# A change to a kernel

A Trainium2 kernel in Tile. Each change is traced through the code before it is run; then its result is given, and at the end why.

## The inputs

From the reference program:

~~~python
kernel_name = 'mk_sandwich_d1_jaxref_r4_adb6c4'
~~~

The reference program's inputs, by name, type and shape:

~~~text
L0_attn_hidden_states: float32 [4, 1024, 256]
L0_attn_attention_mask: float32 [4, 256]
L0_attn_rel_embeddings: float32 [128, 256]
L0_attn_Wq: float32 [256, 256]
L0_attn_bq: float32 [256]
L0_attn_Wk: float32 [256, 256]
L0_attn_bk: float32 [256]
L0_attn_Wv: float32 [256, 256]
L0_attn_bv: float32 [256]
L0_attn_Wo: float32 [256, 256]
L0_attn_bo: float32 [256]
L0_attn_ln_scale: float32 [256]
L0_attn_ln_bias: float32 [256]
L0_ffn_W1: float32 [8, 256, 1024]
L0_ffn_b1: float32 [8, 1024]
L0_ffn_W2: float32 [8, 1024, 256]
L0_ffn_b2: float32 [8, 256]
L0_ffn_Wr: float32 [256, 8]
L0_ffn_br: float32 [8]
~~~

## The kernel

This version passes the check below. Parts that the changes do not touch are left out, as marked.

~~~python
import math
from contextlib import ExitStack
import concourse.bass as bass
import concourse.tile as tile
from concourse import mybir
from concourse._compat import with_exitstack
F32 = mybir.dt.float32
AF = mybir.ActivationFunctionType
ALU = mybir.AluOpType
AX = mybir.AxisListType
PSUM = bass.MemoryType.PSUM
DRAM = bass.MemoryType.DRAM
P = 128
B, S, C = 4, 1024, 256
NH, D = 16, 16
HP = 32
NG = 4
GH = 4
NT = S // P
NTOK = B * S
SPAN = 64
E, FF = 8, 1024
NFC = FF // P
KC = C // P
W = 512
WIN = 3 * P
TW = 255
TC, TP = P, P
HI, LO = 55, 455
QB = 4
NQ = NT // QB
KM = 21
VW = 24
TB = P
NF = -(-((B - 1) * S - E * (TB - 1)) // TB)
NB = (NTOK + E * (TB - 1)) // TB
SLOTS = E * NTOK + NTOK
I32 = mybir.dt.int32
SCALE = 1.0 / math.sqrt(D * 3)
# ... lines 40 to 47 left out
):
# ... lines 49 to 51 left out
    const = ctx.enter_context(tc.tile_pool(name="const", bufs=1))
    small = ctx.enter_context(tc.tile_pool(name="small", bufs=4))
    ident = const.tile([P, P], F32, name="ident")
    nc.sync.dma_start(out=ident, in_=ident_d)
    half = const.tile([P, NT], F32, name="half")
    nc.gpsimd.memset(half, -0.5)
    hbm = ctx.enter_context(tc.tile_pool(name="hbm", bufs=1, space=DRAM))
    x1h = hbm.tile([NTOK + P, C], F32, name="x1h")
    x1a = hbm.tile([NTOK - S, C], F32, name="x1a")
    lists = hbm.tile([SLOTS, 1], I32, name="lists")
    b1h = hbm.tile([E, P, NFC], F32, name="b1h")
    dh = hbm.tile([E, C], F32, name="dh")
    rt = ctx.enter_context(tc.tile_pool(name="rt", bufs=1))
    def stats(agg, src):
        st = small.tile([P, 6], F32, name="st")
        nc.vector.bn_stats(out=st, in_=src)
        nc.vector.bn_aggr(out=agg, in_=st)
    def rsqrt(agg, n, eps):
        ve = small.tile([P, NT], F32, name="ve")
        rs = small.tile([P, NT], F32, name="rs")
        nc.vector.tensor_scalar(ve[:, :n], agg[:, :n, 1], eps, None, ALU.add)
        nc.gpsimd.tensor_tensor(rs[:, :n], ve[:, :n], half[:, :n], ALU.pow)
        return rs
    def normalize(dst, src, agg, rs, i):
        nc.vector.tensor_scalar(dst, src, agg[:, i, 0:1], rs[:, i : i + 1], ALU.subtract, ALU.mult)
    with ExitStack() as ax:
        wts = ax.enter_context(tc.tile_pool(name="wts", bufs=1))
        wq = wts.tile([P, KC, NG * P], F32, name="wq")
        wk = wts.tile([P, KC, NG * P], F32, name="wk")
        wv = wts.tile([P, KC, C], F32, name="wv")
        wo = wts.tile([P, KC, C], F32, name="wo")
        tab = wts.tile([P, NG, 2, TW + 1], F32, name="tab")
        bias = wts.tile([P, NG, 3], F32, name="bias")
        keep = wts.tile([P, 2], F32, name="keep")
        obb = wts.tile([P, 4, C], F32, name="obb")
        mask = wts.tile([P, 2, P], F32, name="mask")
        m4 = wts.tile([P, QB, P], F32, name="m4")
        p_u = ax.enter_context(tc.tile_pool(name="p_u", bufs=7, space=PSUM))
        p_v = ax.enter_context(tc.tile_pool(name="p_v", bufs=1, space=PSUM))
        xin = ax.enter_context(tc.tile_pool(name="xin", bufs=3))
        xts = ax.enter_context(tc.tile_pool(name="xts", bufs=1))
        dram = ax.enter_context(tc.tile_pool(name="dram", bufs=1, space=DRAM))
        xrh = dram.tile([NTOK, C], F32, name="xrh")
        shifts = [[dram.tile([P, GH, W], F32, name=f"shift{n}{m}") for m in range(2)] for n in range(3)]
        def unit():
            return p_u.tile([P, 512], F32, name="u")
        xT = {}
        begun = {}
        def load(b, t, pool=xin):
            xt = begun[b, t] = pool.tile([P, 2, C], F32, name="xt")
            nc.sync.dma_start(out=xt, in_=x_t[b][:, t : t + 2, :])
        def prep(b, t):
            xt = begun[b, t]
            agg = small.tile([P, NT, 2], F32, name="agg")
            for n in range(2):
                stats(agg[:, n, :], xt[:, n, :])
            begun[b, t] = xt, agg, rsqrt(agg, 2, 1e-5)
        def prep1(b, t):
            xt, agg, rs = begun[b, t]
            for n in range(2):
                normalize(xt[:, n, :], xt[:, n, :], agg, rs, n)
            begun[b, t] = xt
        def prep2(b, t):
            xt = begun.pop((b, t))
            if t == 0:
                xT[b] = xts.tile([P, KC, S], F32, name="xT")
# ... lines 118 to 127 left out
        wr = rt.tile([P, KC, E], F32, name="wr")
        brb = rt.tile([P, E], F32, name="brb")
        iota = rt.tile([P, E], F32, name="iota")
        ebase = rt.tile([P, E], F32, name="ebase")
        ones_m = rt.tile([P, P], F32, name="ones_m")
        before = rt.tile([P, P], F32, name="before")
        ids = rt.tile([P, B * NT], I32, name="ids")
        count = rt.tile([P, E], F32, name="count")
        rb = rt.tile([P, E * NFC], F32, name="rb")
        drow = rt.tile([E, C], F32, name="drow")
        dsum = rt.tile([P, C], F32, name="dsum")
        four = rt.tile([P, E], F32, name="four")
        num_e = rt.tile([P, E], F32, name="num_e")
        steps = rt.tile([P, B * NT], F32, name="steps")
        behind_t = rt.tile([P, B * NT], F32, name="behind_t")
        ahead_t = rt.tile([P, B * NT], F32, name="ahead_t")
        def route_setup(sp):
# ... lines 145 to 168 left out
            pad = sp.tile([P, SLOTS // P], I32, name="pad")
            nc.gpsimd.memset(pad, NTOK)
            nc.sync.dma_start(out=lists.rearrange("(p n) o -> p (n o)", p=P), in_=pad)
        def clear(sp):
            zero = sp.tile([P, GH, W - TW - P], F32, name="zero")
            nc.gpsimd.memset(zero, 0.0)
            for pair in shifts:
                for dt, c0 in zip(pair, (TC, TP)):
                    nc.sync.dma_start(out=dt[:, :, :c0], in_=zero[:, :, :c0])
                    nc.sync.dma_start(out=dt[:, :, c0 + TW :], in_=zero[:, :, : W - TW - c0])
            nc.sync.dma_start(out=x1h[NTOK:, :], in_=zero[:, :2, :P])
        def others_setup(sp):
            b1r = sp.tile([E * NFC, P], F32, name="b1r")
            nc.sync.dma_start(out=b1r, in_=b1_d.rearrange("e (f p) -> (e f) p", p=P))
            b2r = sp.tile([E, C], F32, name="b2r")
# ... lines 184 to 186 left out
            b1c = sp.tile([P, E * NFC], F32, name="b1c")
# ... lines 188 to 193 left out
        with tc.tile_pool(name="setup", bufs=1) as sp:
            relr = sp.tile([P, C], F32, name="relr")
            nc.sync.dma_start(out=relr, in_=rel_d)
            raw = sp.tile([P, 2, KC, C], F32, name="raw")
            nc.sync.dma_start(out=raw[:, 1], in_=wk_d.rearrange("(k p) c -> p k c", p=P))
            brow = sp.tile([1, 2, C], F32, name="brow")
            for n, d in enumerate((bq_d, bk_d)):
                nc.sync.dma_start(out=brow[:, n, :], in_=d.rearrange("(o c) -> o c", o=1))
            hot = sp.tile([P, 2, W], F32, name="hot")
            nc.sync.dma_start(out=hot[:, 0, :], in_=hotc_d)
            nc.sync.dma_start(out=hot[:, 1, :], in_=hotp_d)
            gmask = sp.tile([P, NG], F32, name="gmask")
            nc.sync.dma_start(out=gmask, in_=gmask_d)
            nc.sync.dma_start(out=raw[:, 0], in_=wq_d.rearrange("(k p) c -> p k c", p=P))
            for t in range(0, NT, 2):
                load(0, t, sp if t == 6 else xin)
            for n, d in enumerate((bo_d, lns_d, lnb_d, bv_d)):
                nc.sync.dma_start(out=obb[:, n, :], in_=d.partition_broadcast(P))
# ... lines 212 to 221 left out
            bpad = sp.tile([1, 2, NH, HP], F32, name="bpad")
# ... lines 223 to 226 left out
            bcol = sp.tile([P, 2, NG], F32, name="bcol")
# ... lines 228 to 235 left out
            row = sp.tile([P, 5], F32, name="row")
# ... lines 237 to 240 left out
            relT = sp.tile([P, KC, P], F32, name="relT")
# ... lines 242 to 245 left out
            posk = sp.tile([P, NG * P], F32, name="posk")
# ... lines 247 to 251 left out
            far = sp.tile([P, 2, NG, 2], F32, name="far")
            mix = sp.tile([P, 2, NG, P], F32, name="mix")
# ... lines 254 to 275 left out
            for n, w in enumerate((wq, wk)):
                for g in range(NG):
# ... lines 278 to 280 left out
                    wT = turned[n, g] = sp.tile([P, KC, P], F32, name="wT", bufs=2 * NG)
# ... lines 282 to 316 left out
        ctp = ax.enter_context(tc.tile_pool(name="ctp", bufs=1))
        two = ax.enter_context(tc.tile_pool(name="two", bufs=3))
        stg = ax.enter_context(tc.tile_pool(name="stg", bufs=1))
        blk_p = ax.enter_context(tc.tile_pool(name="blk", bufs=4))
        inner = ax.enter_context(ExitStack())
        qkp = inner.enter_context(tc.tile_pool(name="qkp", bufs=2))
        vp = inner.enter_context(tc.tile_pool(name="vp", bufs=NG + 1))
        ring = inner.enter_context(tc.tile_pool(name="ring", bufs=4))
        ptp = inner.enter_context(tc.tile_pool(name="ptp", bufs=2))
        pv = p_v.tile([P, 512], F32, name="pv")
        nc.vector.memset(pv, 0.0)
        proj = {}
        def project(n, what, t):
            b, g = divmod(n, NG)
            gs, ts = slice(g * P, (g + 1) * P), slice(t, t + 512)
            if (n, what) not in proj:
                for m in ("q",) if what == "q" else ("k", "k_hi"):
                    proj[n, m] = qkp.tile([P, S - 2 * P if m == "k_hi" else S], F32, name=m)
            w = wq if what == "q" else wk
            pm = unit()
            for kc in range(KC):
                nc.tensor.matmul(pm, lhsT=w[:, kc, gs], rhs=xT[b][:, kc, ts], start=(kc == 0), stop=(kc == KC - 1))
            if what == "q":
                nc.scalar.activation(proj[n, "q"][:, ts], pm, AF.Identity, bias=bias[:, g, 0:1], scale=SCALE)
            else:
                tl = min(t + 512, S - 2 * P)
                nc.scalar.activation(
# ... lines 344 to 347 left out
        def values(b, t):
            if t == 0:
                vals[b] = []
                for g in range(NG):
                    v = vp.tile([P, NT, GH, VW], F32, name="v")
                    nc.gpsimd.memset(v[:, :, :, D:], 0.0)
                    nc.gpsimd.memset(v[:, :, :, D : D + 1], 1.0)
                    vals[b].append(v)
            pm = unit()
            for j in range(2):
# ... lines 358 to 370 left out
        def tables(u):
# ... lines 372 to 382 left out
            st = stg.tile([P, GH, 2, TW + 1], F32, name="stage")
            for h in range(GH):
                nc.scalar.copy(st[:, h].rearrange("p m w -> p (m w)"), us[h][:, : 2 * (TW + 1)])
            en = small.tile([P, 2, GH], F32, name="ends")
# ... lines 387 to 390 left out
        def skewed(u, m):
            dt = shifts[u % 3][m]
            near[u, m] = nr = ring.tile([P, GH, WIN], F32, name=("qpos", "kpos")[m], bufs=(2, 4)[m])
            skew = bass.AP(tensor=dt.tensor, offset=dt.offset + P - 1, ap=[[GH * W - 1, P], [W, GH], [1, WIN]])
            nc.sync.dma_start(out=nr, in_=skew)
        def mend(u, m):
            if u % NT != (0, NT - 1)[m]:
                for h in range(GH):
                    w = near[u, m][:, h, (0, 2 * P)[m] : (P, 3 * P)[m]]
                    nc.vector.scalar_tensor_tensor(w, mask[:, m, :], ends[u][:, m, h : h + 1], w, ALU.mult, ALU.add)
        kept, most = {}, {}
        def runs(i):
# ... lines 403 to 405 left out
            if x0 + 4 > NT:
                xs.insert(0, (NT - 4, x0, True))
            else:
                xs.insert(0, (z, x0 + 4, False))
            lo, hi = min(x0, NT - 4), x0 + 4
            ys = []
            if lo > 0:
                ys.append((0, lo, True))
            if hi < NT:
                ys.append((hi, NT, False))
            return xs, ys
        banks = {}
        def turn_x(u):
            n, i = divmod(u, NT)
            a, z = max(i - 1, 0), min(i + 2, NT)
            us = banks["x", u] = [unit() for _ in range(GH)]
            for h in range(GH):
                for c in range(a, z):
                    at = (i - c + 1) * P
                    nc.tensor.matmul(
                        us[h][:, (c - a) * P : (c - a + 1) * P], lhsT=near[u - i + c, 1][:, h, at : at + P], rhs=ident,
                        start=(c == a), stop=False, is_transpose=True,
                    )
        def first_x(u):
# ... lines 430 to 432 left out
            xs, _ = runs(i)
            us = banks.pop(("x", u))
            for c0, c1, small_k in xs:
                for h in range(GH):
                    r = h * HP
                    at = 0 if c0 == a else nw
                    nc.tensor.matmul(
                        us[h][:, at : at + (c1 - c0) * P], lhsT=proj[n, "q"][r : r + HP, i * P : (i + 1) * P],
                        rhs=proj[n, "k_hi" if small_k else "k"][r : r + HP, c0 * P : c1 * P],
                        start=False, stop=(c0 == a),
                    )
            kept[u] = ring.tile([P, GH, WIN], F32, name="kept", bufs=5)
            most[u] = small.tile([P, GH, 3], F32, name="mx")
            banks["n", u] = us
        def near_x(u, h0, h1):
            n, i = divmod(u, NT)
            a, z = max(i - 1, 0), min(i + 2, NT)
            nw, w0 = (z - a) * P, (a - i + 1) * P
            us, sn, mx = banks["n", u], kept[u], most[u]
            for h in range(h0, h1):
                nc.vector.tensor_tensor_reduce(
                    out=sn[:, h, w0 : w0 + nw], in0=us[h][:, :nw], in1=near[u, 0][:, h, w0 : w0 + nw],
                    scale=1.0, scalar=-3.0e38, op0=ALU.add, op1=ALU.max, accum_out=mx[:, h, 0:1],
                )
                nc.vector.tensor_reduce(mx[:, h, 1:2], us[h][:, nw:], AX.X, ALU.max)
        def first_y(u):
            n, i = divmod(u, NT)
            a, z = max(i - 1, 0), min(i + 2, NT)
            nw, w0 = (z - a) * P, (a - i + 1) * P
            _, ys = runs(i)
            us = [unit() for _ in range(GH)]
            at = 0
            for c0, c1, small_k in ys:
                for h in range(GH):
                    r = h * HP
                    nc.tensor.matmul(
                        us[h][:, at : at + (c1 - c0) * P], lhsT=proj[n, "q"][r : r + HP, i * P : (i + 1) * P],
                        rhs=proj[n, "k_hi" if small_k else "k"][r : r + HP, c0 * P : c1 * P], start=True, stop=True,
                    )
                at += (c1 - c0) * P
            mx = most.pop(u)
            for h in range(GH):
                nc.vector.tensor_reduce(mx[:, h, 2:3], us[h], AX.X, ALU.max)
            nc.vector.tensor_reduce(m4[:, i % QB, KM - 1 :: HP], mx, AX.X, ALU.max, negate=True)
            for h in range(GH):
                w = kept[u][:, h, w0 : w0 + nw]
                j = h * HP + KM - 1
                nc.gpsimd.tensor_scalar(w, w, m4[:, i % QB, j : j + 1], 1.0, ALU.add, ALU.mult)
        def maxima(blk):
            pm = unit()
            for t in range(QB):
                nc.tensor.transpose(pm[:, t * P : (t + 1) * P], m4[:, t, :], ident)
            return pm
        def add_maxima(blk, pm):
            n, qb = divmod(blk, NQ)
            w = proj[n, "q"][:, qb * 512 : (qb + 1) * 512]
            nc.vector.tensor_tensor(w, w, pm, ALU.add)
        def turn_near(blk, c):
            n, qb = divmod(blk, NQ)
            t0 = qb * QB
            us = banks["s", blk, c] = [unit() for _ in range(GH)]
            a, z = max(c - 1, t0), min(c + 2, t0 + QB)
            for h in range(GH):
                for t in range(a, z):
                    at = (c - t + 1) * P
                    nc.tensor.matmul(
                        us[h][:, (t - t0) * P : (t - t0 + 1) * P], lhsT=kept[n * NT + t][:, h, at : at + P], rhs=ident,
                        start=(t == a), stop=False, is_transpose=True,
                    )
        def second(blk, c):
            n, qb = divmod(blk, NQ)
            t0 = qb * QB
            us = banks.pop(("s", blk, c))
            a, z = max(c - 1, t0), min(c + 2, t0 + QB)
            todo = []
            if a >= z:
                todo.append((t0, t0 + QB, t0 > c))
            else:
                if a > t0:
                    todo.append((t0, a, False))
                if z < t0 + QB:
                    todo.append((z, t0 + QB, True))
            for f0, f1, small_k in todo:
                for h in range(GH):
                    r = h * HP
                    nc.tensor.matmul(
                        us[h][:, (f0 - t0) * P : (f1 - t0) * P],
                        lhsT=proj[n, "k_hi" if small_k else "k"][r : r + HP, c * P : (c + 1) * P],
                        rhs=proj[n, "q"][r : r + HP, f0 * P : f1 * P], start=(a >= z), stop=True,
                    )
            pt = ptp.tile([P, GH, 512], F32, name="pt")
            for h in range(GH):
                nc.scalar.activation(pt[:, h, :], us[h], AF.Exp)
            return pt
        ctxs = {}
        def attend(blk, c, pt, first, last):
            n, qb = divmod(blk, NQ)
            b, g = divmod(n, NG)
            for h in range(GH):
                nc.tensor.matmul(
                    pv[h * HP : h * HP + VW, :], lhsT=vals[b][g][:, c, h, :], rhs=pt[:, h, :], start=first, stop=last
                )
            if not last:
                return
            sv = two.tile([P, 512], F32, name="sv")
            nc.scalar.copy(sv, pv)
            tails.append((blk, sv))
        tails = []
        def divide(blk, sv):
            n, qb = divmod(blk, NQ)
            b, g = divmod(n, NG)
            if b not in ctxs:
                ctxs[b] = ctp.tile([P, NT, C], F32, name="ctx")
            pm = unit()
            for t in range(QB):
                nc.tensor.transpose(pm[:, t * P : (t + 1) * P], sv[:, t * P : (t + 1) * P], ident)
            pw = pm.rearrange("p (t h e) -> p t h e", t=QB, e=HP)
            rc = small.tile([P, QB, GH], F32, name="rc")
            nc.vector.reciprocal(rc, pw[:, :, :, D])
            for t in range(QB):
                nc.vector.tensor_tensor(
                    ctxs[b][:, qb * QB + t, g * GH * D : (g + 1) * GH * D].rearrange("p (h e) -> p h e", e=D),
                    pw[:, t, :, :D], rc[:, t, :].unsqueeze(2).to_broadcast([P, GH, D]), ALU.mult,
                )
            if g == NG - 1:
                finish(b, qb)
        def others(e):
            w2 = []
            for n in range(2):
                w2.append(ctp.tile([P, NFC // 2, C], F32, name="w2", tag="o", bufs=2))
                nc.sync.dma_start(
                    out=w2[n], in_=w2_d[e, n * FF // 2 : (n + 1) * FF // 2].rearrange("(f p) c -> p f c", p=P)
                )
            lift = small.tile([P, NFC, HP], F32, name="lift", bufs=2)
            nc.vector.memset(lift, 0.0)
            nc.vector.tensor_copy(lift[:, :, :E], rb[:, e * NFC : (e + 1) * NFC].unsqueeze(2).to_broadcast([P, NFC, E]))
            nc.vector.memset(lift[:, :, e : e + 1], 0.0)
            begun[e] = w2, lift
        def others2(e):
            w2, lift = begun.pop(e)
            pm = unit()
            for f in range(NFC):
                r = f % 4 * HP
                nc.tensor.matmul(
                    pm[r : r + HP, :C], lhsT=lift[:, f, :], rhs=w2[f // 4][:, f % 4, :], start=(f < 4), stop=(f >= 4)
                )
            nc.vector.tensor_tensor(dsum, dsum, pm[:, :C], ALU.add)
            if e == E - 1:
                pm = unit()
                nc.tensor.matmul(pm[:E, :C], lhsT=four, rhs=dsum, start=True, stop=True)
                nc.vector.tensor_tensor(drow, drow, pm[:E, :C], ALU.add)
                nc.sync.dma_start(out=dh, in_=drow)
        queue = []
        def finish(b, hf):
            HT = NT // 2
            t_0 = hf * HT
            ctx_, o = ctxs[b], ctp.tile([P, HT, C], F32, name="o", bufs=2)
            agg = [small.tile([P, HT, 2], F32, name=f"agg{n}", bufs=2) for n in range(3)]
            rs, keep_ = {}, {}
            def turn(t):
                pm = unit()
                for n in range(2):
                    for k in range(KC):
                        at = (n * KC + k) * P
                        nc.tensor.transpose(pm[:, at : at + P], ctx_[:, t_0 + t + n, k * P : (k + 1) * P], ident)
                cT = two.tile([P, 512], F32, name="cT", tag="sv")
                nc.scalar.copy(cT, pm)
                xr = xin.tile([P, 2, C], F32, name="xr", tag="xt")
                r0 = (b * NT + t_0 + t) * P
                nc.sync.dma_start(out=xr, in_=xrh[r0 : r0 + 2 * P, :].rearrange("(t p) c -> p t c", p=P))
                keep_[t] = cT, xr
            def out_proj(t):
                cT, xr = keep_.pop(t)
                pm = unit()
                for n in range(2):
                    for k in range(KC):
                        nc.tensor.matmul(
                            pm[:, n * C : (n + 1) * C], lhsT=cT[:, (n * KC + k) * P : (n * KC + k + 1) * P],
                            rhs=wo[:, k, :], start=(k == 0), stop=(k == KC - 1),
                        )
                nc.vector.tensor_tensor(o[:, t : t + 2, :], pm.rearrange("p (t c) -> p t c", t=2), xr, ALU.add)
                for n in range(2):
                    stats(agg[0][:, t + n, :], o[:, t + n, :])
                if t == HT - 2:
                    rs[0] = rsqrt(agg[0], HT, 1e-7)
            def scale(t):
                for n in range(t, t + 2):
                    w = o[:, n, :]
                    nc.vector.scalar_tensor_tensor(w, w, agg[0][:, n, 0:1], obb[:, 1, :], ALU.subtract, ALU.mult)
                    nc.vector.scalar_tensor_tensor(w, w, rs[0][:, n : n + 1], obb[:, 2, :], ALU.mult, ALU.add)
            def scaled(t):
                for n in range(2):
                    stats(agg[1][:, t + n, :], o[:, t + n, :])
                if t == HT - 2:
                    rs[1] = rsqrt(agg[1], HT, 1e-5)
                xt = xin.tile([P, 2, C], F32, name="xt")
                nc.sync.dma_start(out=xt, in_=x_t[b][:, t_0 + t : t_0 + t + 2, :])
                keep_[t] = xt
            def residual(t):
                xt = keep_.pop(t)
                for n in range(2):
                    normalize(o[:, t + n, :], o[:, t + n, :], agg[1], rs[1], t + n)
                nc.gpsimd.tensor_tensor(o[:, t : t + 2, :], o[:, t : t + 2, :], xt, ALU.add)
                r0 = (b * NT + t_0 + t) * P
                for d in (x1h, x1a) if b < B - 1 else (x1h,):
                    nc.sync.dma_start(out=d[r0 : r0 + 2 * P, :].rearrange("(t p) c -> p t c", p=P), in_=o[:, t : t + 2, :])
            def again(t):
                for n in range(2):
                    stats(agg[2][:, t + n, :], o[:, t + n, :])
                if t == HT - 2:
                    rs[2] = rsqrt(agg[2], HT, 1e-5)
            lg = small.tile([P, HT, E], F32, name="lg", bufs=2)
            def logits0(t):
                xn = keep_[t] = two.tile([P, 2, C], F32, name="xn", tag="sv")
                for n in range(2):
                    normalize(xn[:, n, :], o[:, t + n, :], agg[2], rs[2], t + n)
            def logits(t):
                xn = keep_.pop(t)
                pm = unit()
                for n in range(2):
                    for k in range(KC):
                        at = (n * KC + k) * P
                        nc.tensor.transpose(pm[:, at : at + P], xn[:, n, k * P : (k + 1) * P], ident)
                x2 = two.tile([P, 512], F32, name="x2", tag="sv")
                nc.scalar.copy(x2, pm)
                keep_[t] = x2
            def logits2(t):
                x2 = keep_.pop(t)
                pl = unit()
                for n in range(2):
                    for k in range(KC):
                        at = (n * KC + k) * P
                        nc.tensor.matmul(
                            pl[:, n * E : (n + 1) * E], lhsT=x2[:, at : at + P], rhs=wr[:, k, :],
                            start=(k == 0), stop=(k == KC - 1),
                        )
                nc.vector.tensor_tensor(
                    lg[:, t : t + 2, :], pl[:, : 2 * E].rearrange("p (t e) -> p t e", t=2),
                    brb.unsqueeze(1).to_broadcast([P, 2, E]), ALU.add,
                )
            acc = small.tile([P, HT, E], F32, name="acc", bufs=2)
            def choose():
                mx = small.tile([P, HT], F32, name="big")
                nc.vector.tensor_reduce(mx, lg, AX.X, ALU.max)
                io = iota.unsqueeze(1).to_broadcast([P, HT, E])
                nc.vector.tensor_tensor(lg, lg, mx.unsqueeze(2).to_broadcast([P, HT, E]), ALU.is_equal)
                nc.vector.tensor_tensor(lg, lg, io, ALU.mult)
                ix = small.tile([P, HT], F32, name="ix")
                nc.vector.tensor_reduce(ix, lg, AX.X, ALU.min)
                nc.vector.tensor_tensor(lg, io, ix.unsqueeze(2).to_broadcast([P, HT, E]), ALU.is_equal)
                for t in range(HT):
                    nc.vector.tensor_copy(acc[:, t, :], count)
                    nc.vector.tensor_tensor(count, count, lg[:, t, :], ALU.add)
            def place():
                pm = unit()
                pk = pm[:, : HT * E]
                nc.tensor.matmul(pk, lhsT=before, rhs=lg.rearrange("p n e -> p (n e)"), start=True, stop=False)
                nc.tensor.matmul(pk, lhsT=ones_m, rhs=acc.rearrange("p n e -> p (n e)"), start=False, stop=True)
                nc.vector.tensor_tensor(
                    acc, pk.rearrange("p (n e) -> p n e", e=E), ebase.unsqueeze(1).to_broadcast([P, HT, E]), ALU.add
                )
                nc.vector.tensor_tensor(acc, acc, lg, ALU.mult)
                sl = small.tile([P, HT], F32, name="sl")
                nc.vector.tensor_reduce(sl, acc, AX.X, ALU.add)
                si = small.tile([P, HT], I32, name="si")
                nc.vector.tensor_copy(si, sl)
                keep_["si"] = si
            def scatter(t):
                nc.gpsimd.indirect_dma_start(
                    out=lists[:, :], out_offset=bass.IndirectOffsetOnAxis(ap=keep_["si"][:, t : t + 1], axis=0),
                    in_=ids[:, b * NT + t_0 + t : b * NT + t_0 + t + 1], in_offset=None,
                )
            pairs = range(0, HT, 2)
            for t in pairs:
                queue.append((turn, t))
                if t:
                    queue.append((out_proj, t - 2))
            queue.append((out_proj, HT - 2))
            for f in (scale, scaled, residual, again):
                for t in pairs:
                    queue.append((f, t))
            for t in pairs:
                queue.append((logits0, t))
                if t:
                    queue.append((logits2, t - 2))
                queue.append((logits, t))
            queue.append((logits2, HT - 2))
            queue.append((choose,))
            queue.append((place,))
            part = b - (B - 2) if hf and b >= B - 2 else None
            plan = [] if part is None else [(need, part), (spread, part), (slots, part)]
            for t in range(HT):
                queue.append((scatter, t))
                if plan:
                    queue.append(plan.pop(0))
            if part == 0:
                for j in range(NF):
                    queue.append((begin, j))
        NBS = (NF, NB - NF)
        sized, found = {}, {}
        def need(part):
            pm = unit()
            nc.tensor.matmul(pm[:, :E], lhsT=ones_m, rhs=count, start=True, stop=True)
            num = blk_p.tile([P, E], F32, name="num")
            nc.vector.tensor_copy(num, pm[:, :E])
            n = (B - 1) * NT if part == 0 else B * NT
            bound = ahead_t if part == 0 else behind_t
            over = blk_p.tile([P, E, B * NT], F32, name="over", bufs=1)
            nc.vector.tensor_tensor(
                over[:, :, :n], num.unsqueeze(2).to_broadcast([P, E, n]), bound[:, :n].unsqueeze(1).to_broadcast([P, E, n]),
                ALU.is_ge if part == 0 else ALU.is_gt,
            )
            each = blk_p.tile([P, E], F32, name="each")
            nc.vector.tensor_reduce(each, over[:, :, :n], AX.X, ALU.add)
            sized[part] = each
        def spread(part):
            each = sized[part]
            done = None
            if part:
                done = sized["done"]
                nc.vector.tensor_tensor(each, each, done, ALU.subtract)
            cum = blk_p.tile([P, E + 1], F32, name="cum")
            nc.vector.memset(cum, 0.0)
            for e in range(E):
                nc.vector.tensor_tensor(cum[:, e + 1 : e + 2], cum[:, e : e + 1], each[:, e : e + 1], ALU.add)
            if part == 0:
                nc.vector.tensor_scalar(cum, cum, float(NF), None, ALU.min)
                done = sized["done"] = blk_p.tile([P, E], F32, name="done", bufs=1)
                nc.vector.tensor_tensor(done, cum[:, 1:], cum[:, :E], ALU.subtract)
            base = blk_p.tile([P, E], F32, name="base")
            nc.vector.tensor_scalar(base, cum[:, :E], -float(TB), -float(E * NTOK), ALU.mult, ALU.add)
            nc.vector.tensor_tensor(base, base, ebase, ALU.add)
            if part:
                step = blk_p.tile([P, E], F32, name="step")
                nc.vector.tensor_scalar(step, done, float(TB), None, ALU.mult)
                nc.vector.tensor_tensor(base, base, step, ALU.add)
            sized[part] = cum, base
        def slots(part):
            cum, base = sized[part]
            n = NBS[part]
            hot = blk_p.tile([P, n, E + 1], F32, name="hot", bufs=1)
            nc.vector.tensor_tensor(
                hot, cum.unsqueeze(1).to_broadcast([P, n, E + 1]), steps[:, :n].unsqueeze(2).to_broadcast([P, n, E + 1]), ALU.is_le
            )
            one = blk_p.tile([P, n, E], F32, name="one", bufs=1)
            nc.vector.tensor_tensor(one, hot[:, :, :E], hot[:, :, 1:], ALU.subtract)
            at = hot[:, :, :E]
            nc.vector.tensor_tensor(
                at, base.unsqueeze(1).to_broadcast([P, n, E]), behind_t[:, :n].unsqueeze(2).to_broadcast([P, n, E]), ALU.add
            )
            nc.vector.tensor_tensor(at, at, one, ALU.mult)
            nc.vector.tensor_tensor(one, one, num_e.unsqueeze(1).to_broadcast([P, n, E]), ALU.mult)
            both = blk_p.tile([P, 2, n], F32, name="both", bufs=2)
            nc.vector.tensor_reduce(both[:, 0, :], at, AX.X, ALU.add)
            nc.vector.tensor_scalar(both[:, 0, :], both[:, 0, :], float(E * NTOK), None, ALU.add)
            nc.vector.tensor_reduce(both[:, 1, :], one, AX.X, ALU.add)
            res = blk_p.tile([P, 2, n], I32, name="res", bufs=2)
            nc.vector.tensor_copy(res, both)
            found[part] = both, res
        live = {}
        def begin(i):
            part, j = (0, i) if i < NF else (1, i - NF)
            both, res = found[part]
            at = nc.sync.value_load(res[0:1, 0, j : j + 1], min_val=0, max_val=E * NTOK)
            it = blk_p.tile([P, 1], I32, name="it", bufs=NF + 4)
            nc.sync.dma_start(out=it, in_=lists[bass.ds(at, TB), :])
            live[i] = {"it": it, "e": res[0:1, 1, j : j + 1]}
        def weights(i):
            v = live[i]
            e = bass.ds(nc.sync.value_load(v["e"], min_val=0, max_val=E - 1), 1)
            b1s = v["b1s"] = blk_p.tile([P, NFC], F32, name="b1s", bufs=6)
            nc.sync.dma_start(out=b1s, in_=b1h[e].rearrange("o p f -> (o p) f"))
            dr = v["dr"] = e_p[0].tile([P, C], F32, name="dr", bufs=4)
            nc.sync.dma_start(out=dr, in_=dh[e].to_broadcast([P, C]))
            w1 = v["w1"] = w_p[0].tile([P, KC, FF], F32, name="w1")
            nc.sync.dma_start(out=w1, in_=w1_d[e].rearrange("o (k p) f -> p (o k) f", p=P))
            w2 = v["w2"] = w_p[0].tile([P, NFC, C], F32, name="w2")
            nc.sync.dma_start(out=w2, in_=w2_d[e].rearrange("o (f p) c -> p (o f) c", p=P))
        def gather(i):
            v = live[i]
            x = v["x"] = e_p[0].tile([P, C], F32, name="x", bufs=7)
            nc.gpsimd.indirect_dma_start(
                out=x, out_offset=None, in_=x1a[:, :] if i < NF else x1h[:, :],
                in_offset=bass.IndirectOffsetOnAxis(ap=v["it"][:, 0:1], axis=0),
            )
        def measure(i):
            v = live[i]
            agg = small.tile([P, NT, 2], F32, name="agg")
            stats(agg[:, 0, :], v["x"])
            v["agg"] = agg, rsqrt(agg, 1, 1e-5)
        def center(i):
            v = live[i]
            xn = v["xn"] = e_p[0].tile([P, C], F32, name="xn", bufs=2)
            normalize(xn, v["x"], *v["agg"], 0)
        def turn_in(i):
            v = live[i]
            pm = unit()
            for k in range(KC):
                nc.tensor.transpose(pm[:, k * P : (k + 1) * P], v["xn"][:, k * P : (k + 1) * P], ident)
            x2T = v["x2T"] = e_p[0].tile([P, KC, TB], F32, name="x2T", bufs=2)
            nc.scalar.copy(x2T.rearrange("p k t -> p (k t)"), pm[:, :C])
        def layer1(i):
            v = live[i]
            h = v["h"] = e_p[0].tile([P, NFC, TB], F32, name="h", bufs=2)
            for f0 in range(0, NFC, 4):
                ph = unit()
                for j in range(4):
                    f = f0 + j
                    for kc in range(KC):
                        nc.tensor.matmul(
                            ph[:, j * TB : (j + 1) * TB], lhsT=v["w1"][:, kc, f * P : (f + 1) * P], rhs=v["x2T"][:, kc, :],
                            start=(kc == 0), stop=(kc == KC - 1),
                        )
                for j in range(4):
                    f = f0 + j
                    hp, b = ph[:, j * TB : (j + 1) * TB], v["b1s"][:, f : f + 1]
                    if j % 2 == 0:
                        nc.scalar.activation(h[:, f, :], hp, AF.Relu, bias=b)
                    else:
                        nc.vector.tensor_scalar(h[:, f, :], hp, b, 0.0, ALU.add, ALU.max)
        def layer2(i):
            v = live[i]
            py = unit()[:, :C]
            for f in range(NFC):
                nc.tensor.matmul(py, lhsT=v["h"][:, f, :], rhs=v["w2"][:, f, :], start=(f == 0), stop=(f == NFC - 1))
            agg = small.tile([P, NT, 2], F32, name="agg")
            ys = v["ys"] = e_p[0].tile([P, C], F32, name="ys", bufs=3)
            nc.vector.tensor_tensor(ys, py, v["dr"], ALU.add)
            stats(agg[:, 0, :], ys)
            v["agg"] = agg, rsqrt(agg, 1, 1e-5)
        def close(i):
            v = live.pop(i)
            y = e_p[0].tile([P, C], F32, name="y", bufs=4)
            normalize(y, v["ys"], *v["agg"], 0)
            nc.vector.tensor_tensor(y, y, v["x"], ALU.add)
            nc.gpsimd.indirect_dma_start(
                out=out_r, out_offset=bass.IndirectOffsetOnAxis(ap=v["it"][:, 0:1], axis=0),
                in_=y, in_offset=None, bounds_check=NTOK - 1, oob_is_err=False,
            )
        NU = B * NG * NT
        ORDER = {0: list(range(NT)), 1: [(3 + c) % NT for c in range(NT)]}
        pend = []
        def where(blk, m):
            return blk, ORDER[blk % NQ][m]
        def keys(blk, m):
            c = ORDER[blk % NQ][m]
            pend.append((blk, c, second(blk, c), m == 0, m == NT - 1))
        def sums(keep):
            if len(pend) > keep:
                attend(*pend.pop(0))
        def extras(u):
            n, i = divmod(u, NT)
            b, g = divmod(n, NG)
            if u >= NU:
                return
            if u % 3 == 1 and u // 3 < E:
                others(u // 3)
            if u % 3 == 0 and 1 <= u // 3 <= E:
                others2(u // 3 - 1)
            if g == 0 and i < 4 and b:
                values(b, 2 * i)
            if n + 1 < NU // NT:
                if i == 4:
                    project(n + 1, "q", 0)
                    project(n + 1, "k", 0)
                elif i == 5:
                    project(n + 1, "k", 512)
                elif i == 6:
                    project(n + 1, "q", 512)
                if g == NG - 1 and b + 1 < B and 1 <= i < 5:
                    prep2(b + 1, 2 * i - 2)
        def ahead(u, f, lag):
            n, i = divmod(u, NT)
            b, g = divmod(n, NG)
            if u < NU and g == NG - 1 and b + 1 < B and 0 <= i - lag < 4:
                f(b + 1, 2 * (i - lag))
        for what in ("q", "k"):
            for t in (0, 512):
                project(0, what, t)
        for u in range(3):
            tables(u)
            skewed(u, 1)
            if u < 2:
                skewed(u, 0)
            values(0, 2 * u)
        values(0, 6)
        for u, m in ((0, 1), (1, 1), (0, 0)):
            mend(u, m)
        def slot():
            if queue:
                f, *args = queue.pop(0)
                f(*args)
        for u in range(NU + QB):
            blk, s = u // QB - 1, u % QB
            one = u < NU
            two_ = blk >= 0
            if s == 0:
                slot()
                ahead(u, load, 0)
                if one:
                    turn_x(u)
                if one:
                    first_x(u)
                if two_:
                    pm = maxima(blk)
                if one:
                    near_x(u, 0, 2)
                if two_:
                    add_maxima(blk, pm)
                if one:
                    near_x(u, 2, GH)
                sums(0)
                if two_:
                    turn_near(*where(blk, 2 * s))
                if tails:
                    divide(*tails.pop(0))
                if two_:
                    keys(blk, 2 * s)
                if u + 2 < NU:
                    mend(u + 2, 1)
                ahead(u, prep, 0)
                slot()
                if u + 3 < NU:
                    tables(u + 3)
                    skewed(u + 3, 1)
                if 0 < u + 2 < NU:
                    skewed(u + 2, 0)
                sums(0)
                slot()
                if two_:
                    turn_near(*where(blk, 2 * s + 1))
                if two_:
                    keys(blk, 2 * s + 1)
                if not one:
                    slot()
                    slot()
                if u + 1 < NU:
                    mend(u + 1, 0)
                ahead(u, prep1, 1)
                if one:
                    first_y(u)
                extras(u)
            else:
                ahead(u, load, 0)
                if two_:
                    turn_near(*where(blk, 2 * s))
                if two_:
                    keys(blk, 2 * s)
                slot()
                if one:
                    turn_x(u)
                if one:
                    first_x(u)
                if one:
                    near_x(u, 0, GH)
                slot()
                if u + 2 < NU:
                    mend(u + 2, 1)
                sums(0)
                if u + 3 < NU:
                    tables(u + 3)
                    skewed(u + 3, 1)
                if 0 < u + 2 < NU:
                    skewed(u + 2, 0)
                if u + 1 < NU:
                    mend(u + 1, 0)
                if tails:
                    divide(*tails.pop(0))
                sums(0)
                if two_:
                    turn_near(*where(blk, 2 * s + 1))
                ahead(u, prep1, 1)
                if two_:
                    keys(blk, 2 * s + 1)
                if one:
                    first_y(u)
                slot()
                if not one:
                    slot()
                    slot()
                ahead(u, prep, 0)
                extras(u)
        while pend:
            sums(0)
        divide(*tails.pop(0))
        inner.close()
        w_p = [ax.enter_context(tc.tile_pool(name="w_p", bufs=3))]
        e_p = [ax.enter_context(tc.tile_pool(name="e_p", bufs=2))]
        started = []
        def start(i):
            for j in range(len(started), min(i + 1, NB)):
                if j >= NF:
                    if queue:
                        break
                    begin(j)
                gather(j)
                started.append(j)
        start(3)
        for i in range(2):
            weights(i)
        for i in range(2):
            measure(i)
        center(0)
        turn_in(0)
        for i in range(NB):
            if i + 1 < NB:
                center(i + 1)
            layer1(i)
            if i:
                close(i - 1)
            slot()
            if i + 2 < NB:
                while len(started) <= i + 2:
                    slot()
                    start(i + 4)
                weights(i + 2)
            if i + 1 < NB:
                turn_in(i + 1)
            slot()
            if i + 2 < NB:
                measure(i + 2)
            start(i + 4)
            layer2(i)
            slot()
            slot()
        close(NB - 1)
_INS = [
    "L0_attn_hidden_states", "L0_attn_rel_embeddings", "L0_attn_Wq", "L0_attn_bq", "L0_attn_Wk", "L0_attn_bk",
    "L0_attn_Wv", "L0_attn_bv", "L0_attn_Wo", "L0_attn_bo", "L0_attn_ln_scale", "L0_attn_ln_bias",
    "L0_ffn_W1", "L0_ffn_b1", "L0_ffn_W2", "L0_ffn_b2", "L0_ffn_Wr", "L0_ffn_br",
]
def _bucket(r):
    a = abs(r)
    if a <= 32:
        return 31 if a < 32 else 32
    n = math.ceil(round(math.log(a / 32) / math.log(127 / 32) * 31, 9)) + 32
    return n if r > 0 else -n
def _constants():
    import numpy as np
    clip = lambda n: min(max(n, 0), 2 * SPAN - 1)
    hotc = np.zeros((P, W), np.float32)
    hotp = np.zeros((P, W), np.float32)
    for s in range(W):
        hotc[clip(_bucket(255 - s) + SPAN), s] = 1.0
        hotp[clip(-_bucket(255 - s) + SPAN), s] = 1.0
    gmask = np.zeros((P, NG), np.float32)
    sel = np.zeros((P, P), np.float32)
    for g in range(4):
        gmask[g * HP : g * HP + D, g] = 1.0
        sel[g * HP + D, g * HP : (g + 1) * HP] = 1.0
    esel = np.zeros((E, E, P), np.float32)
    for e in range(E):
        esel[e, e, :] = 1.0
    iota = np.tile(np.arange(E, dtype=np.float32) - E, (P, 1))
    return {"ident": np.eye(P, dtype=np.float32), "hotc": hotc, "hotp": hotp, "gmask": gmask,
            "sel": sel, "esel": esel, "iota": iota}
def kernel(**inputs):
    import numpy as np
    import concourse.bacc as bacc
    from concourse.bass_utils import run_bass_kernel_spmd
    nc = bacc.Bacc("TRN2", target_bir_lowering=False, num_devices=1)
    given = {name: np.ascontiguousarray(inputs[name]) for name in _INS}
    given.update(_constants())
    arrays, args = {}, []
    for name, a in given.items():
        arrays[f"in_{name}_dram"] = a
        args.append(nc.dram_tensor(f"in_{name}_dram", a.shape, mybir.dt.from_np(a.dtype), kind="ExternalInput").ap())
    out = nc.dram_tensor("out_dram", (B, S, C), F32, kind="ExternalOutput").ap()
    with tile.TileContext(nc) as tc:
        tile_layer(tc, *args, out)
    r = run_bass_kernel_spmd(nc, [arrays], core_ids=[0])
    return r.results[0]["out_dram"]
~~~

## The check

Each version is built for the chip and then run in the instruction-level simulator with its race detector on. The run must end, and the outputs must be finite and agree with the reference within bounds. A version can fail by a data race, a semaphore race, a deadlock, NaN or inf, wrong values, a read of memory that it has not written, or a refusal by the build. The simulator fills memory that was never written with NaN and refuses most reads of bytes that still belong to an earlier tile. Tile gives a tile its slot at its first write; tiles of one tag take their slots in the order in which the code first writes them, while other ready work may be reordered; a deadlock over slots is found when the kernel is built.

## Change 1, to the kernel above

~~~diff
--- before.py
+++ after.py
@@ -697,6 +697,8 @@
                 si = small.tile([P, HT], I32, name="si")
                 nc.vector.tensor_copy(si, sl)
                 keep_["si"] = si
+            def rest():
+                pass
             def scatter(t):
                 nc.gpsimd.indirect_dma_start(
                     out=lists[:, :], out_offset=bass.IndirectOffsetOnAxis(ap=keep_["si"][:, t : t + 1], axis=0),
@@ -723,8 +725,8 @@
             plan = [] if part is None else [(need, part), (spread, part), (slots, part)]
             for t in range(HT):
                 queue.append((scatter, t))
-                if plan:
-                    queue.append(plan.pop(0))
+                for _ in range(2 if b < B - 1 else 4):
+                    queue.append(plan.pop(0) if plan else (rest,))
             if part == 0:
                 for j in range(NF):
                     queue.append((begin, j))
~~~

### Trace

1. Hunk by hunk.
 - First hunk: adds `def rest(): pass` in `finish`. It emits no instruction and touches no buffer, bank or semaphore.
 - Second hunk: after each `(scatter, t)`, two entries (b < 3) or four (b = 3) are queued, from `plan` while it lasts, then `(rest,)`. It moves `spread` and `slots` among the scatters and delays all later entries. No shape or index changes.

2. Python form. `f, *args = queue.pop(0)` on `(rest,)` gives an empty `args`, so `rest()` is legal. For part 0 the order becomes scatter 0, need, spread, scatter 1, slots, rest, and so on; for part 1 need, spread and slots all follow scatter 0. `need` reads `count`, last written in `choose`, which is queued earlier. None of the three reads `lists`. The plan has 3 entries against 8 or 16 places, so all are queued, before `begin`.

3. Queue lengths. HT = 4: 4 turn/out_proj, 8 of scale to again, 6 logits, choose, place make 20. Before: 24 per call, 27 or 44 with a plan. After: 32 for b < 3, plus NF begins for (2,1), and 40 for b = 3. NF = ceil(2056/128) = 17, NB = 5112//128 = 39, so (2,1) queues 49.

4. Is anything popped too late for its Python use? There are three slots per u below 128. `finish(b, qb)` comes in the divide at u = 32b+32+4qb. From 32 to 64 there are 96 slots for 64 entries. From 96 to 128 there are 96 for 32+49 = 81, so all 17 begins have run before u = 128 and `start(3)` finds `live[0..3]`.

5. The tail. At u = 128, 40 entries arrive; 4 slots follow there, then 5 each at 129 to 131, making 19. So 21 remain, and `finish(3,1)` brings 61. The expert loop pops 4 a trip: 60 by the end of i = 14, the last at the first slot of i = 15. Started tiles reach 17 at i = 12. At i = 15 `len(started) <= i + 2` is 17 <= 17, the queue is empty, and `start(19)` begins 17, 18, 19 with `found[1]` set. Gathers from `x1h` thus follow every `residual`. Live `x` tiles then are 15 to 19, five of seven; `it` has 21 slots.

6. Does the delay close a cycle on `ctx`, one slot in `ctp`? `ctxs[1]` is first written by the divide of blk 8 at u = 40. Its slot needs both `turn` calls of (0,1), which read `ctxs[0]`. The divides at 32 and 40 have 24 slots between them. Before, the turns were entries 25 and 26, already after that write; now they are 33 and 34, popped at u = 43 (32 entries are gone by the end of 42). The blocked write holds one `unit()` bank of seven and one `rc`; its `sv` is freed by the transposes. Does the work up to u = 43 fit six banks? The printed calls there take groups of four or one and consume a group before the next: turn_x through near_x, turn_near through keys, first_y. maxima adds one to four. The line allocating banks in `tables` is left out; its printed copies index `us[h]` for GH = 4. `turn` itself needs one bank, a `two` slot and an `xt` slot. None waits on ctx 1, so no cycle appears; the other ready work can advance to the turns. The divide of blk 9 is at u = 44, after them. The same holds at 72/75 and 104/107.

7. Shared tags in the new places. Tag "sv" has 3 slots: the queue holds at most two (cT pair, or x2 with xn), and no `slot()` lies between the `sv` copy and its divide. Tag "xt": batch 0's entries end by u = 53, before loads at 56. Tag "rs" has 4: rests follow scatters only, so each queue `rs` keeps its short span, one live; the expert loop holds two at most, giving three. `lg`, `acc` and `o` have two slots for entries run in order.

8. DRAM. `begin` still follows all scatters of (2,1), and `begin(17)` waits for the empty queue. Scatter and list reads keep their program order, and Tile generates the semaphores from it.

9. Weighing. The riskiest point is the longer wait of the `ctx` 1 write, closed by `queue.append((turn, t))` being reached at u = 43 without needing that write. The expert phase is closed by `if queue: break` with the draining `while`. A pass is forecast, with a small remainder for a slot deadlock.

Verdict before the run: it passes the check (chance of passing: 86 in 100).

### Result

The version deadlocked.

~~~text
DeadlockException: Deadlock detected!
Tile ctx_6464 (needed by I-6472, InstTensorTensor from kernel.py::553) is waiting for a slot of tag 'ctx' (without tag= or offset=, a tile's tag is its name) of pool 'ctp' (bufs=1); all of that tag's slots are held by ctx_1676.
Tile u_6562 (needed by I-6570, InstMatmult from kernel.py::498) is waiting for a slot of tag 'u' (without tag= or offset=, a tile's tag is its name) of pool 'p_u' (bufs=7); all of that tag's slots are held by u_6465, u_6543, u_6544, u_6545, u_6546, u_6560, u_6561.
If the tiles on a line above must be live at the same time, raise bufs= for their tag or give some of them another tag.
  line 1103, in kernel: with tile.TileContext(nc) as tc:
~~~

## Trying a fix

The build reports that I-6472, the first `ctxs[1]` write, waits for `ctx_1676`, batch 0's tile; a `turn_near` matmul then finds all seven banks taken. Recounted, `u_6465` is `divide`'s `pm` at u = 40, `u_6543` to `u_6546` are `first_y(40)`'s, and `u_6560` to `u_6562` open `turn_near(9, 5)` at u = 41. Those `first_y` reductions are Vector work behind I-6472; likely they are held with it. The freeing turns of (0,1) were entries 25 and 26, popped at u = 40; the first half's eight rests make them 33 and 34, at u = 43, behind the exhausted banks. They must return to u = 40. Batches 1 and 2 repeat this. A second `ctx` slot costs 8 KiB, likely too much, so only first halves with another batch following lose their rests.

~~~diff
--- before.py
+++ after.py
@@ -726,5 +726,5 @@
             for t in range(HT):
                 queue.append((scatter, t))
-                for _ in range(2 if b < B - 1 else 4):
+                for _ in range(2 * hf if b < B - 1 else 4):
                     queue.append(plan.pop(0) if plan else (rest,))
             if part == 0:
~~~

First halves of batches 0 to 2 queue 24 entries again, so both turns are popped at u = 40, 72 and 104, before `first_y` takes its banks. Second halves keep their rests and all plan entries. From u = 96 there are 24 + 49 = 73 entries for 96 slots, so every early `begin` runs. Batch 3 has no later `ctx` write. Its 61 remaining entries in the expert phase are the untested risk, though the x and `it` counts fit. Chance of passing: 88 in 100.

The patched version passed the check.

The run confirms that with 24 entries in those first halves the kernel builds and passes; it was not run on a chip. It cures the cycle and gives up eight rests in each of three first halves, while second halves and batch 3 keep theirs. It does not single out Vector order as the link. The recurrence for batches 1 and 2, mended too, was never run alone, and the space remark on a second `ctx` slot is an untested estimate.

## Why change 1 failed

The deciding rule is that a slot passes on only after its last reader, and that tiles of one tag take their slots in code order. When a write waits for a slot whose last reader comes later in the code, that reader must still be able to get its own bank, although the blocked write may hold up the work behind it that frees banks.

In the passing kernel both turns were issued after `divide` but before `first_y(40)`, and they need only TensorE, ScalarE and a DMA, so the blocked Vector write could not stop them. That position protected the single `ctx` slot; nothing in the code enforces it.

On a chip. The build stops while the instructions are being ordered, so no program exists and nothing reaches a chip.

The trace in hindsight. Step 6 went wrong. It posed the right question and had the right numbers, then closed on "consume a group before the next". It assumed that the consumers could run while the `ctx` write was blocked, without asking which engine they use.

`first_y` frees its banks with `nc.vector.tensor_reduce(mx[:, h, 2:3], us[h], AX.X, ALU.max)`, on the same engine as the blocked `nc.vector.tensor_tensor` of `divide`. The Trainium skill's PSUM page calls the VectorE queue strict FIFO. If the same order is kept while the program is built, which fits the list of held banks, four banks stay held, `divide` keeps one, and the next `turn_near` needs four: nine against seven.

The step also said that `turn` "itself needs one bank" and that nothing it needs waits on ctx 1, but that bank's first write comes after those of `turn_near` in the tag's order. Its "same holds at 72/75 and 104/107" rests on the same false closing; the build stopped before it could test those places, and the patched version restores the early turns there too. Step 9 repeats the error where it takes `queue.append((turn, t))` as reached without that write. The queue counts in steps 3 to 5 recount correctly.

To carry over. When a change delays the last readers of a tile further past the first write that waits for its slot, list every PSUM bank allocated in between with the engine that frees it. Where the engine's order is kept while the program is built, count as held those whose freeing work stands behind the blocked write on its engine; and count the delayed reader's own bank at its place in its tag's order.
